# A change to a kernel

A Trainium2 kernel in raw Bass. Each change is traced through the code before it is run; then its result is given, and at the end why.

## The inputs

From the reference program:

~~~python
kernel_name = 'mk_xattn_ffn_d1_seqx_r4_ca4cc9'
~~~

The reference program's inputs, by name, type and shape:

~~~text
x: float32 [2, 512, 256]
ctx_1024: float32 [2, 1024, 256]
L0_xattn_W_Q: float32 [256, 256]
L0_xattn_b_Q: float32 [256]
L0_xattn_W_K: float32 [256, 256]
L0_xattn_b_K: float32 [256]
L0_xattn_W_V: float32 [256, 256]
L0_xattn_b_V: float32 [256]
L0_xattn_W_O: float32 [256, 256]
L0_xattn_b_O: float32 [256]
L0_ffn_router_w: float32 [8, 256]
L0_ffn_router_bias: float32 [8]
L0_ffn_sw1: float32 [256, 512]
L0_ffn_sw3: float32 [256, 512]
L0_ffn_sw2: float32 [512, 256]
L0_ffn_ew1: float32 [8, 256, 256]
L0_ffn_ew2: float32 [8, 256, 256]
~~~

## The kernel

This version passes the check below. Parts that the changes do not touch are left out, as marked.

~~~python
from contextlib import ExitStack
import concourse.bass as bass
from concourse import mybir
F32 = mybir.dt.float32
F32R = mybir.dt.float32r
BF16 = mybir.dt.bfloat16
I32 = mybir.dt.int32
ALU = mybir.AluOpType
ACT = mybir.ActivationFunctionType
AX = mybir.AxisListType
P = 128
B, S, T, D = 2, 512, 1024, 256
NH, DK = 16, 16
NE, HS = 8, 512
HT = HS // P
N = 512
KT = D // P
GH = 4
NG = B * NH // GH
HG = NH // GH
QT = S // P
KP = T // P // 2
# ... lines 23 to 31 left out
DVE_ENDS = 6
# ... lines 33 to 38 left out
NTL = EARLY + NE + 9
XW = D + 1
XV = 8
NQ = (NTL + 1) // 2
SHARED = EARLY // 2
YR = 6
# ... lines 45 to 47 left out
def xattn_ffn(nc, x, ctxT, wqT, wkT, wvT, woP, smalls, bias_rows, sw1, sw3, sw2, ew1, ew2, out):
# ... lines 49 to 60 left out
    def around_unit(n):
        todo = []
# ... lines 63 to 70 left out
        if 0 <= g < NG:
# ... lines 72 to 77 left out
            if g == DVE_ENDS and r == 12:
                todo += [("norm", g)]
        g = big - 2
        if 0 <= g < DVE_ENDS:
            if r == 5:
                todo += [("sums", g)]
# ... lines 84 to 90 stand in the diff
        if 0 <= i < 8:
            todo += [("h_part", i // 4, i % 4 // KT, i % KT)]
        r = n - (NG - 2) * UG
        if 1 <= r <= 4:
            todo += [("stats2", 0, r - 1)]
        if r == 5:
            todo += [("var2", 0)]
        if r == 9:
            todo += [("norm2", 0)]
        if r == 12:
            todo += [("xpose2", 0)]
# ... lines 102 to 108 stand in the diff
    steps = [("stats", 0), ("rstd", 0), ("split", 0), ("split", 1), ("norm1", 0), ("split", 2), ("split", 3)]
    steps += [("job", 0), ("job", 1), ("job", 2), ("mid", 0), ("mid", 1), ("mid", 2), ("job", 3), ("mid", 3)]
    steps += [("job", 4), ("mid", 4), ("split", 4), ("job", 5), ("mid", 5), ("stats", 1), ("rstd", 1)]
    steps += [("job", 6), ("mid", 6), ("job", 7), ("mid", 7), ("norm1", 1), ("job", 8), ("job", 9)]
    steps += [("split", 5), ("split", 6), ("job", 10)]
# ... lines 114 to 122 left out
    steps.append(("clear",))
    for n in range(NU + 6):
        if n < NU:
            steps.append(("unit", n, n + LEAD if n + LEAD < NU else None))
# ... lines 127 to 166 stand in the diff
            for i in range(2):
                tile_at[("score", st[1], i)] = len(tile_at)
        if st[0] == "negmax" and st[1] or st[0] == "sums" and st[1] < DVE_ENDS:
            tile_at[st] = len(tile_at)
# ... lines 171 to 184 left out
    with ExitStack() as ctx:
        def sb(name, shape, dt):
            return ctx.enter_context(nc.sbuf_tensor(name, shape, dt))
        def sem(name):
            return ctx.enter_context(nc.semaphore(name))
        psum = ctx.enter_context(nc.psum_tensor("psum", [P, 8, N], F32))
        bank = [psum[:, i, :] for i in range(8)]
        acc = bank[3]
# ... lines 193 to 195 left out
        SWH = sb("SWH", [P, NSW, 1024], F32R)
        WH = sb("WH", [P, 10, N], F32R)
        XT = sb("XT", [P, 8, N], F32R)
        PB = sb("PB", [P, PR, 2 * N], F32)
        VA = sb("VA", [P, B, 8, NH, DK + 1], F32)
# ... lines 201 to 204 left out
        RAW = sb("RAW", [P, 2, N], F32)
        TMP = sb("TMP", [P, 3, N], F32)
        RU = sb("RU", [P, N], F32R)
# ... lines 208 to 217 left out
        selr = sb("selr", [P, P], F32R)
# ... lines 219 to 232 left out
        exp_in = sb("exp_in", [P, 1], F32)
# ... lines 234 to 249 left out
        U = [TMP[:, 0, :], TMP[:, 1, :]]
        RC = TMP[:, 2, :]
# ... lines 252 to 263 left out
        ys = [va[1][:, i * N:(i + 1) * N] for i in range(4)] + [TMP[:, i, :] for i in range(2)]
        hs = [RAW[:, i, :] for i in range(2)]
        xb = [[WH[:, 2 * i + u, :] for u in range(2)] for i in range(2)]
        hb = [[WH[:, 4 + 2 * i + u, :] for u in range(2)] for i in range(2)]
# ... lines 268 to 271 left out
        before = sb("before", [P, NE, NE], F32)
# ... lines 273 to 285 left out
        qs_d = nc.dram_tensor("qs_d", (B, 2, 2, DK, 2, GH, N), F32, kind="Internal").ap()
        xs_d = nc.dram_tensor("xs_d", (NTL * P, XW), F32, kind="Internal").ap()
        ys_d = nc.dram_tensor("ys_d", (NTL * P + 2 * B * S, D), F32, kind="Internal").ap()
        ks_d = nc.dram_tensor("ks_d", (B, 2, 2, 2, DK, 2, GH, N), F32, kind="Internal").ap()
# ... lines 290 to 316 left out
        kq_full = sem("kq_full")
        kq_lo = sem("kq_lo")
# ... lines 319 to 325 stand in the diff
        exp_done = sem("exp_done")
        pv_done = sem("pv_done")
        u_ready = sem("u_ready")
# ... lines 329 to 345 left out
        h_full = sem("h_full")
# ... lines 347 to 358 left out
        x_sorted = [sem(f"x_sorted{b}") for b in range(B)]
        xs_loaded = [sem(f"xs_loaded{i}") for i in range(len(LOADS))]
# ... lines 361 to 366 stand in the diff
        x_lo = sem("x_lo")
        h_done = sem("h_done")
        gelu_done = sem("gelu_done")
        h_turned = sem("h_turned")
        h_hi = sem("h_hi")
        h_lo = sem("h_lo")
        y_done = sem("y_done")
# ... lines 374 to 388 stand in the diff
            return bqk[:, m:m + 1] if kind == "Q" else bqk[:, 2 + m:3 + m]
        @block.sync
        def _(sp):
# ... lines 392 to 401 left out
            def store_parts(c):
                kind, b, m, tb = kq_jobs[c]
# ... lines 404 to 407 left out
                dst = ks_d[b, m, :, tb] if kind == "K" else qs_d[b, m]
# ... lines 409 to 437 left out
                    sp.wait_ge(exp_done, tile_at[("negmax", g)] + 1)
# ... lines 439 to 447 left out
            def load_chunk(c):
# ... lines 449 to 453 left out
                dst = RAW[:, c % 2, :]
                if c >= 4:
                    dst = dst.rearrange("p (k n) -> p k n", k=2)
                sp.dma_start(dst, chunk_src(c)).then_inc(wraw_loaded[c % 2], 16)
# ... lines 458 to 468 left out
            def sums_out(g):
                sp.wait_ge(u_ready, g + 1)
                if g:
                    sp.wait_ge(su_recip, g)
                sp.dma_start(sums16[:, :], U[g % 2][DK::32, :]).then_inc(su_loaded, 16)
            def sums_in(g):
# ... lines 475 to 481 stand in the diff
                sp.wait_ge(xn_ready, 12 + 4 * b)
                sp.wait_ge(pv_done, 4 * HG * KP * (b + 1))
                dst = xq[b].rearrange("p (t c) -> p t c", c=XW)
                sp.dma_start(dst[:, :, 0:D], xn[:, 4 * b:4 * b + 4, :]).then_inc(x_copied[b], 16)
            def fill_xs():
                sp.wait_ge(blank_ready, 1)
                src = blank.rearrange("p (o c) -> p o c", o=1).broadcast_to([P, NTL, XW])
                sp.dma_start(xs_d.rearrange("(n p) c -> p n c", p=P), src).then_inc(xs_filled, 16)
            def load_xs(i):
# ... lines 491 to 496 left out
                if lo == XV + 10:
                    sp.wait_ge(x_lo, SHARED)
# ... lines 499 to 541 left out
        def _(pool):
# ... lines 543 to 568 left out
            def guess_rstd(n, ts):
                pool.wait_ge(var_ready, n)
                pool.tensor_tensor(rstd0[:, ts], ve[:, ts], mhalf[:, :], ALU.pow).then_inc(rstd_guess, 1)
# ... lines 572 to 588 left out
            def negated_maxima(g):
                hi, lo = nhl[:, g % 2, :, 0, :], nhl[:, g % 2, :, 1, :]
# ... lines 591 to 597 stand in the diff
                splits_done[0] += 1
                pool.wait_ge(pool_chain, splits_done[0])
                pool.tensor_tensor(lo, nv, raw(hi), ALU.subtract).then_inc(negm_ready, 1)
            pool.wait_ge(ld_small, 16)
            pool.tensor_scalar(rw[:, 0], rw_raw, 1.0, 1.0, ALU.mult, ALU.mult).then_inc(pool_chain, 1)
# ... lines 603 to 606 left out
            pool.tensor_scalar(wo_hl[0], woraw, 1.0, 1.0, ALU.mult, ALU.mult).then_inc(pool_chain, 1)
# ... lines 608 to 673 left out
                    pool.wait_ge(exp_done, tile_at[("sums", g - 2)] + 1)
# ... lines 675 to 690 left out
            def sort_x(b):
# ... lines 692 to 694 left out
                for k, rows_k in enumerate((xnf[:, 4 * b * XW:4 * (b + 1) * XW], xq[b])):
                    if k:
                        pool.wait_ge(x_copied[b], 16)
                    for t in range(4):
                        at = pos[:, b, 4 * k + t:4 * k + t + 1]
# ... lines 700 to 707 stand in the diff
            pool.wait_ge(pv_done, 4 * NG * KP)
            write_ids(xq[1], 1, 1)
            guess_rstd(4, slice(4, 8))
# ... lines 711 to 717 left out
        def _(act):
            def split_high(i):
                it = splits[i]
                if it[0] == "w":
                    act.wait_ge(ld_w[it[1]], 16)
                    act.activation(w_hl[it[1]][0], wraw[:, it[1]], ACT.Copy).then_inc(split_hi, 1)
                else:
                    act.wait_ge(ld_ctx[it[2] if it[1] == 0 else 2], 16)
                    c = 2 * it[1] + it[2]
                    act.activation(R1[:, c, :], PB[:, c, :], ACT.Copy).then_inc(split_hi, 1)
            def job(n):
                kind, b, m, tb = jobs[n]
# ... lines 730 to 737 left out
                if kind in "KQ":
# ... lines 739 to 742 left out
                    if c >= PARTS_RING:
# ... lines 744 to 748 left out
                        act.activation(parts[c % PARTS_RING][:, 0, :], bank[n % 4][:, :], ACT.Identity,
                                       bias=kq_bias(kind, m)).then_inc(job_free[n % 4], 1)
                    else:
                        act.activation(parts[c][:, 0, :], bank[n % 4][:, :], ACT.Identity,
                                       bias=kq_bias(kind, m)).then_inc(kq_hi, 1)
            def unit(n):
# ... lines 755 to 762 left out
                for i in range(2):
                    t = tile_at[("score", n, i)]
                    act.wait_ge(scores_done, t + 1)
                    act.activation(PB[:, n % PR, i * N:(i + 1) * N], bank[t % 3], ACT.Exp,
                                   scale=DK ** -0.5).then_inc(exp_done, 1)
            def hidden(p):
                tb, k = pairs[p]
# ... lines 770 to 776 stand in the diff
                if e >= 4:
                    act.wait_ge(ht_ready, e - 3)
                act.activation(PB[:, e % 4, N:], h_bank(p, 0), ACT.Silu).then_inc(g_ready, 1)
            def group(kind, q):
                w = width(q)
                if kind == "tx":
# ... lines 783 to 785 left out
                    act.activation(xb[q % 2][0][:, 0:w], bank[0][:, 0:w], ACT.Copy).then_inc(x_hi, 1)
                elif kind == "th":
# ... lines 788 to 790 left out
                    act.activation(hs[q % 2][:, 0:w], bank[1][:, 0:w], ACT.Gelu).then_inc(gelu_done, 1)
                elif kind == "tt":
                    act.wait_ge(h_turned, q + 1)
                    if q >= 2:
# ... lines 795 to 804 stand in the diff
            act.activation(KS[0][:, :, :].rearrange("p j t -> p (j t)"), one_col[:, 0:1].broadcast_to([P, GH * N]),
                           ACT.Copy).then_inc(ks_init, 1)
            for st in steps:
# ... lines 808 to 813 left out
                elif st[0] == "evac" and st[1] < DVE_ENDS:
# ... lines 815 to 821 left out
                    act.activation(U[g % 2], acc, ACT.Copy).then_inc(u_ready, 1)
                elif st[0] == "norm" and st[1] < DVE_ENDS:
                    g = st[1]
                    act.wait_ge(rc_ready, g + 1)
# ... lines 826 to 832 stand in the diff
                    act.wait_ge(scores_done, tile_at[st] + 1)
                    if g:
                        act.wait_ge(a_lo, g)
                    act.activation(RC, bank[tile_at[st] % 3], ACT.Copy).then_inc(exp_done, 1)
# ... lines 837 to 843 stand in the diff
                    act.wait_ge(scores_done, t + 1)
                    act.wait_ge(bias_loaded[(g - 1) % 2], 64 * ((g - 1) // 2 + 1))
# ... lines 846 to 852 stand in the diff
                    b = st[1]
# ... lines 854 to 861 stand in the diff
                    group(*st)
        @block.vector
        def _(dve):
# ... lines 865 to 869 left out
            def variances(b):
                ts = slice(4 * b, 4 * b + 4)
                for t in range(4 * b, 4 * b + 4):
                    last = dve.bn_aggr(mv[:, t, :], stats[:, t, :])
                link(last)
                dve.tensor_scalar(ve[:, ts], mv[:, ts, 1], EPS, None, ALU.add).then_inc(var_ready, 1)
# ... lines 876 to 895 left out
            def job(n):
                kind, b, m, tb = jobs[n]
# ... lines 898 to 946 left out
            def gates(b):
                s_, both, prod = (rt[b][:, i] for i in (2, 8, 9))
                dst = cube(b, 760, 4, NE)
# ... lines 950 to 969 left out
            def hidden(p):
                tb, k = pairs[p]
# ... lines 972 to 975 left out
                emptied, count = (h_free[p % 2], 1) if 2 <= p < HT else freed(("h", p))
                dve.tensor_tensor(gt, gt, h_bank(p, 1), ALU.mult).then_inc(emptied, 1)
                dve.wait_ge(emptied, count)
# ... lines 979 to 985 stand in the diff
                if half:
                    ring_wait(("y", tb))
                else:
                    dve.wait_ge(y_half, tb + 1)
                for t in range(2 * half, 2 * half + 2):
                    src = ring_bank(("y", tb), half)[:, (t % 2) * D:(t % 2 + 1) * D]
                    dst = x_sb[:, 4 * tb + t, :]
                    last = dve.tensor_tensor(dst, src, dst, ALU.add)
                if half:
                    last.then_inc(slot_empty(("y", tb)), 1)
                    dve.wait_ge(*freed(("y", tb)))
# ... lines 997 to 1008 left out
                dve.tensor_copy(rk, ring_bank(("rank", b))[:, 0:40]).then_inc(slot_empty(("rank", b)), 1)
# ... lines 1010 to 1021 left out
            def place_early(part):
                w = work[0]
                tiles, first, ends = spots(0)
                full, rest, key, order, tile, move, jump = (w[:, 512 + NE * i:520 + NE * i] for i in range(7))
# ... lines 1026 to 1051 left out
            def place_late(part):
                w = work[1]
                tiles, first, ends = spots(1)
                count, jump = w[:, 512:520], w[:, 520:528]
                base, grid = cube(1, 480, 4, NE), cube(1, 568, 4, NE)
                if part == 0:
                    total, rank = totals(1)
# ... lines 1059 to 1067 left out
            def experts(b):
# ... lines 1069 to 1086 left out
            def combine(b, t):
                dve.wait_ge(yk_loaded[t], 16 * (b + 1))
                dst = x_sb[:, 4 * b + t, :]
                for k in range(2):
                    last = dve.scalar_tensor_tensor(out=dst, in0=yk[:, t, k], scalar=gk[:, b, k, t:t + 1], in1=dst,
                                                    op0=ALU.mult, op1=ALU.add)
                    if k == 0:
                        link(last)
# ... lines 1095 to 1101 stand in the diff
                    hi, lo = xb[q % 2]
                    dve.tensor_tensor(lo[:, 0:w], bank[0][:, 0:w], raw(hi[:, 0:w]), ALU.subtract).then_inc(x_lo, 1)
                else:
                    dve.wait_ge(h_hi, q + 1)
# ... lines 1106 to 1118 stand in the diff
            def xt_low(i, b, src):
                dve.wait_ge(t2_hi, 2 * b + i + 1)
                return dve.tensor_tensor(xt_hl[1][:, i, b, :], src, raw(xt_hl[0][:, i, b, :]), ALU.subtract)
# ... lines 1122 to 1124 left out
            for st in steps:
                if st[0] == "mid":
                    job(st[1])
                elif st[0] == "clear":
                    dve.wait_ge(job_free[3], job_frees(3, NJ))
                    dve.memset(acc, 0.0).then_inc(acc_zero, 1)
                elif st[0] == "split" and splits[st[1]][:2] != ("c", 1):
                    split_low(st[1])
                elif st[0] == "stats":
                    dve.wait_ge(ld_x[st[1]], 16)
                    for t in range(4 * st[1], 4 * st[1] + 4):
                        last = dve.bn_stats(stats[:, t, :], x_sb[:, t, :])
# ... lines 1137 to 1142 left out
                elif st[0] == "stats2":
                    b, t = st[1:]
                    dve.wait_ge(*freed(("oproj", b)))
# ... lines 1146 to 1148 left out
                elif st[0] == "norm2":
                    b = st[1]
                    if b == 1:
                        dve.wait_ge(bias_loaded[(NG - 1) % 2], 64 * (NG // 2))
# ... lines 1153 to 1155 left out
                elif st[0] == "evac" and st[1] >= DVE_ENDS:
                    g = st[1]
                    dve.wait_ge(pv_done, 4 * (g + 1) * KP)
                    dve.wait_ge(rc_ready, g - 1)
# ... lines 1160 to 1166 stand in the diff
                    dve.scalar_tensor_tensor(out=ao[g % HG][1], in0=RC, scalar=bias, in1=raw(ao[g % HG][0]),
                                             op0=ALU.add, op1=ALU.subtract).then_inc(a_lo, 1)
                elif st[0] == "xpose2":
                    b = st[1]
                    ring_wait(st)
                    xt_low(0, b, ring_bank(st, 0))
                    xt_low(1, b, ring_bank(st, 1)).then_inc(slot_empty(st), 1)
                elif st[0] == "router":
                    route(st)
                elif st[0] == "max":
                    maxima(st[1])
                elif st[0] == "unit" and st[2] is not None:
# ... lines 1179 to 1187 stand in the diff
                    if g:
                        dve.wait_ge(su_split, g)
                    dve.reciprocal(rsum16[:, :], sums16[:, :]).then_inc(su_recip, 1)
                    if g >= DVE_ENDS:
# ... lines 1192 to 1196 left out
                elif st[0] == "oproj":
                    b = st[1]
                    dve.wait_ge(bo_added, 8)
                    ring_wait(st)
                    for i in range(2):
                        t = 4 * b + 2 * i
                        dst = x_sb[:, t:t + 2, :]
                        src = ring_bank(st, i).rearrange("p (t n) -> p t n", t=2)
                        last = dve.tensor_tensor(dst, src, dst, ALU.add)
                    last.then_inc(slot_empty(st), 1)
# ... lines 1207 to 1214 left out
                elif st[0] == "experts":
                    experts(st[1])
                elif st[0] == "gates":
# ... lines 1218 to 1224 stand in the diff
            def product(dst, a_hl, b_hl, first=True, last=True):
                for i, (u, v) in enumerate(((0, 0), (0, 1), (1, 0))):
                    r = pe.matmul(dst, a_hl[u], b_hl[v], start=first and i == 0, stop=last and i == 2)
                return r
            def job(n):
                kind, b, m, tb = jobs[n]
# ... lines 1231 to 1238 left out
                elif kind == "K":
                    pe.wait_ge(w_lo, 1)
                    pe.wait_ge(ctx_lo[b], tb + 1)
# ... lines 1242 to 1252 left out
                else:
                    pe.wait_ge(w_lo, 3)
                    pe.wait_ge(ctx_lo[b], 1 if m < 2 else 2)
                    for t in range(2):
                        c0 = (2 * m + t) % 4 * P
# ... lines 1258 to 1261 left out
            def hidden_part(p, i, kt):
                tb, k = pairs[p]
                w, c0 = SWH[:, 2 * i + kt, :], k * P
# ... lines 1265 to 1272 stand in the diff
                else:
                    pe.wait_ge(exp_done, t - 2)
            def score(n, i):
# ... lines 1276 to 1280 left out
                pe.matmul(bank[t % 3], KS[s][rows, j, kp * P:(kp + 1) * P], QS[s][rows, j, :],
                          start=True, stop=True).then_inc(scores_done, 1)
            def maxima(m, half):
                g, r = m // UG, m % UG
                s, j, qt = g % SLOTS, r // QT, r % QT
                rows = slice(half * HP, (half + 1) * HP)
                return pe.matmul(ring_bank(("max", m), half), QS[s][rows, j, qt * P:(qt + 1) * P],
                                 KS[s][rows, j, :], start=True, stop=True)
# ... lines 1289 to 1297 left out
            def load_experts(q):
                ts = tiles_of(q)
# ... lines 1300 to 1305 left out
            def group(kind, q):
                ts = tiles_of(q)
                if kind == "tx":
# ... lines 1309 to 1320 left out
                    for j, i in enumerate(ts):
                        for kt in range(KT):
                            c0 = j * D + kt * P
                            r = pe.transpose(bank[0][:, c0:c0 + P], rows_of(i, i + 1)[:, 0, kt * P:(kt + 1) * P], ident[:, :])
                    r.then_inc(x_turned, 1)
                elif kind == "th":
                    pe.wait_ge(x_lo, q + 1)
                    if q == 0:
                        pe.wait_ge(w_split, NCH)
                    else:
                        pe.wait_ge(gelu_done, q)
                    for j, i in enumerate(ts):
                        for kt in range(KT):
                            c0 = j * D + kt * P
# ... lines 1335 to 1337 left out
                elif kind == "tt":
                    pe.wait_ge(gelu_done, q + 1)
# ... lines 1340 to 1343 left out
                    for c in range(2 * len(ts)):
                        r = pe.transpose(bank[2][:, c * P:(c + 1) * P], hs[q % 2][:, c * P:(c + 1) * P], ident[:, :])
# ... lines 1346 to 1359 stand in the diff
                pe.matmul(bank[3], identb[:, :], RU[:, :].bitcast(BF16)[:, 0:N], start=True, stop=True)
            for st in steps:
                if st[0] == "job":
                    job(st[1])
                elif st[0] == "unit":
# ... lines 1365 to 1370 left out
                    if m is not None:
                        if m % UG == 0:
                            stack_wait(m // UG)
                        ring_wait(("max", m))
# ... lines 1375 to 1388 stand in the diff
                        tile_wait(tile_at[st])
# ... lines 1390 to 1396 stand in the diff
                        last = pe.matmul(o[0:2 * GH, qt * P:(qt + 1) * P],
                                         nhl[:, g % 2, qt].rearrange("p c j -> p (c j)"), identr[:, :],
                                         start=True, stop=True)
                    last.then_inc(turned, 1)
                elif st[0] == "pv":
                    q, kk, ch = st[1:]
                    cols = slice(ch * N // 2, (ch + 1) * N // 2)
                    g, kp = q // KP, q % KP
                    if kk == 0 and ch == 0:
                        pe.wait_ge(exp_done, tiles_upto(4 * q + 3))
                        if kp == 0:
                            if g:
                                pe.wait_ge(u_ready, g)
# ... lines 1410 to 1412 left out
                    for j in range(GH):
                        last = pe.matmul(acc[32 * j:32 * j + DK + 1, cols], VA[:, b, kp + KP * kk, GH * hg + j, :],
                                         PB[:, (4 * q + j) % PR, kk * N:(kk + 1) * N][:, cols],
                                         start=(kp == kk == ch == 0), stop=(kp == KP - 1 and kk == ch == 1))
                    last.then_inc(pv_done, 1)
                elif st[0] == "sums":
# ... lines 1419 to 1438 stand in the diff
                        for t in range(2):
                            t0 = (2 * i + t) * P
                            for hg in groups:
                                last = product(o[:, t * D:(t + 1) * D], [a[:, t0:t0 + P] for a in ao[hg]],
# ... lines 1443 to 1449 stand in the diff
                    ring_wait(st)
                    for i in range(2):
# ... lines 1452 to 1458 stand in the diff
                        pe.wait_ge(rw_split, 1)
                        pe.wait_ge(*freed(("xpose2", b)))
                        ring_wait(("router", b))
                    o = ring_bank(("router", b))
                    for kt in range(KT):
# ... lines 1464 to 1477 stand in the diff
                        if p < 2:
                            ring_wait(("h", p))
                            pe.wait_ge(w_split, NSW)
# ... lines 1481 to 1490 stand in the diff
                        ring_wait(("y", tb))
                        pe.wait_ge(ht_ready, HT * tb + HT)
                    o = ring_bank(("y", tb), t // 2)[:, (t % 2) * D:(t % 2 + 1) * D]
                    for i in range(HT):
                        w, c0 = SWH[:, 4 + i // 2, :], (i % 2) * D
                        r = product(o, [h[:, t * P:(t + 1) * P] for h in hid[i]],
                                    [w[:, u * N + c0:u * N + c0 + D] for u in range(2)], i == 0, i == HT - 1)
# ... lines 1498 to 1504 stand in the diff
                    pe.wait_ge(order_consts, 14)
                    pe.wait_ge(both_ready, b + 1)
                    o = ring_bank(st)
                    for t in range(4):
                        pe.matmul(o[:, t * NE:(t + 1) * NE], lower[:, :], both_b[:, t, :], start=True, stop=t == 0)
                        for i in range(t):
# ... lines 1511 to 1517 stand in the diff
    return ap.bitcast(F32)
_OUTS = [((1024, 256), 'float32')]
def kernel(**inputs):
# ... lines 1521 to 1550 left out
    for name, v in data.items():
        v = _np.ascontiguousarray(v)
        arrays[f"in_{name}_dram"] = v
        args.append(nc.dram_tensor(f"in_{name}_dram", v.shape, _mybir.dt.from_np(v.dtype), kind="ExternalInput").ap())
    args.append(nc.dram_tensor("out_0_dram", (B * S, D), F32, kind="ExternalOutput").ap())
# ... lines 1556 to 1558 left out
~~~

## The check

Each version is built for the chip and then run in the instruction-level simulator with its race detector on. The run must end, and the outputs must be finite and agree with the reference within bounds. A version can fail by a data race, a semaphore race, a deadlock, NaN or inf, wrong values, a read of memory that it has not written, or a refusal by the build. The simulator fills memory that was never written with NaN and refuses most reads of bytes that still belong to an earlier tile. The race detector takes semaphore waits and drains, with what follows from them, as order. Queue order serves between TensorE's matmuls and transposes, except in the row-tile case below; on another engine it does not order a compute instruction's write after an earlier compute instruction's read, whatever the distance. It also counts as data races, when nothing orders them, two engines on one PSUM bank and 32-partition quadrant, reads included; two matmuls from different row tiles of one tiling mode into one bank and quadrant; and two Pool instructions in which different Q7 cores both read or both write the same 16 partitions, the cores being counted from each operand's start partition. A wait on an engine's compute instruction covers its earlier compute instructions. Most reads of SBUF or PSUM bytes last written under another tensor's name are refused, padding included.

## Change 1, to the kernel above

~~~diff
--- before.py
+++ after.py
@@ -84,7 +84,7 @@
             if r == 9:
                 todo += [("norm", g)]
         if n == (HG + 1) * UG + 13:
-            todo += [("oproj_part", 0), ("oproj", 0)]
+            todo += [("oproj_part", 0, 0, HG - 1), ("oproj", 0)]
         if n == NU + 4:
             todo += [("h", 0)]
         i = n - (NG - 1) * UG - H_FIRST
@@ -102,7 +102,7 @@
         if 14 <= r <= 17:
             todo += [("logits", 0, r - 14)]
         for at, kind in ((18, ("router", 0)), (20, ("choose", 0, 0)), (20, ("choose", 0, 1)), (22, ("rank", 0)),
-                         (23, ("place", 0, 0)), (23, ("place", 0, 1)), (24, ("experts", 0)), (29, ("gates", 0))):
+                         (23, ("place", 0, 0)), (28, ("place", 0, 1)), (29, ("experts", 0)), (30, ("gates", 0))):
             if r == at:
                 todo += [kind]
         return todo
@@ -127,40 +127,53 @@
         steps += around_unit(n)
     pairs = [(tb, k) for tb in range(2) for k in range(HT)]
     later = [("h_part", i // 4, i % 4 // KT, i % KT) for i in range(8, 16)]
-    steps += later[:4] + [("h", 1)] + later[4:] + [("h", 2), ("sums", NG - 1), ("norm", NG - 1), ("oproj_part", 1)]
-    steps += [("h", 3), ("oproj", 1), ("tx", 0), ("y", 0, 0)] + [("stats2", 1, t) for t in range(4)] + [("th", 0)]
-    steps += [("var2", 1), ("tx", 1), ("y", 0, 1), ("y", 0, 2), ("norm2", 1), ("y", 0, 3), ("add_y", 0, 0)]
-    steps += [("add_y", 0, 1), ("xpose2", 1), ("tt", 0), ("th", 1), ("tx", 2), ("exp_table",)]
-    steps += [("logits", 1, t) for t in range(4)] + [("router", 1), ("ty", 0), ("tt", 1), ("choose", 1, 0), ("th", 2)]
-    steps += [("choose", 1, 1), ("tx", 3), ("rank", 1), ("place", 1, 0), ("ty", 1), ("place", 1, 1), ("h_mm", 4)]
-    steps += [("th", 3), ("tt", 2), ("experts", 1), ("h_mm", 5), ("h", 4), ("ty", 2), ("tt", 3), ("h_mm", 6), ("h", 5)]
-    steps += [("h_mm", 7), ("h", 6), ("tx", 4), ("h", 7), ("ty", 3), ("tx", 5), ("th", 4), ("gates", 1)]
+    steps += later[:4] + [("h", 1), ("h", 2), ("oproj_part", 1, 0, 2), ("sums", NG - 1), ("oproj_part", 1, 2, 3)]
+    steps += [("norm", NG - 1), ("tx", 0), ("tx_lo", 0), ("oproj", 1)] + later[4:] + [("stats2", 1, t) for t in range(4)]
+    steps += [("var2", 1), ("h", 3), ("th", 0), ("tx", 1), ("y", 0, 0), ("tt", 0), ("norm2", 1), ("tx_lo", 1)]
+    steps += [("xpose2", 1), ("tt_lo", 0), ("y", 0, 1), ("tx", 2), ("tx_lo", 2), ("add_y", 0, 0), ("exp_table",)]
+    steps += [("logits", 1, t) for t in range(4)] + [("router", 1), ("choose", 1, 0), ("th", 1), ("y", 0, 2), ("tt", 1)]
+    steps += [("choose", 1, 1), ("tt_lo", 1), ("rank", 1), ("place", 1, 0), ("ty", 0), ("place", 1, 1), ("th", 2)]
+    steps += [("tx", 3), ("tx_lo", 3), ("ty", 1), ("y", 0, 3), ("add_y", 0, 1), ("th", 3), ("tt", 2), ("tt_lo", 2)]
+    steps += [("experts", 1), ("gates", 1), ("h_mm", 4), ("h", 4), ("ty", 2), ("tt", 3), ("tt_lo", 3), ("h_mm", 5)]
+    steps += [("h", 5), ("ty", 3), ("h_mm", 6), ("h", 6), ("h_mm", 7), ("h", 7), ("gelu_table",), ("tx", 4), ("tx_lo", 4)]
+    steps += [("tx", 5), ("th", 4), ("tx_lo", 5)]
     for q in range(6, NQ + 3):
         for kind, r in (("tx", q), ("th", q - 1), ("tt", q - 2), ("ty", q - 3)):
             if SHARED <= r < NQ:
                 steps.append((kind, r))
+                if kind in ("tx", "tt"):
+                    steps.append((kind + "_lo", r))
         if 0 <= q - NQ + 1 < 4:
             steps.append(("combine", 0, q - NQ + 1))
-    steps += [("y", 1, 0), ("y", 1, 1), ("y", 1, 2), ("y", 1, 3), ("add_y", 1, 0), ("add_y", 1, 1)]
+    steps += [("y", 1, t) for t in range(4)] + [("add_y", 1, 0), ("add_y", 1, 1)]
     steps += [("combine", 1, t) for t in range(4)]
     def tiles_of(q):
         return range(2 * q, min(2 * q + 2, NTL))
     def width(q):
         return D * len(tiles_of(q))
     ring_at = {}
+    tail_slot = {("oproj", 1): 0, ("xpose2", 1): 1, ("y", 0): 0, ("router", 1): 1, ("rank", 1): 1, ("h", 4): 1,
+                 ("h", 5): 0, ("h", 6): 1, ("h", 7): 0, ("y", 1): 1}
+    used = [0, 0]
+    def take(st):
+        slot = len(ring_at) % 2
+        if st in tail_slot:
+            slot = (ring_at[("h", 0)][0] + tail_slot[st]) % 2
+        ring_at[st] = slot, used[slot]
+        used[slot] += 1
     for st in steps:
         if st[0] == "unit" and st[2] is not None:
-            ring_at[("max", st[2])] = len(ring_at)
+            take(("max", st[2]))
         if st[0] in ("max", "oproj", "xpose2", "rank") or st == ("negmax", 0) or st[0] == "h_mm":
-            ring_at[("h", st[1]) if st[0] == "h_mm" else st] = len(ring_at)
-        if st[0] == "sums" and st[1] >= DVE_ENDS:
-            ring_at[st] = len(ring_at)
+            take(("h", st[1]) if st[0] == "h_mm" else st)
+        if st[0] == "sums" and DVE_ENDS <= st[1] < NG - 1:
+            take(st)
         if st[0] == "y" and st[2] == 3:
-            ring_at[("y", st[1])] = len(ring_at)
+            take(("y", st[1]))
         if st[0] == "logits" and st[2] == 3:
-            ring_at[("router", st[1])] = len(ring_at)
+            take(("router", st[1]))
         if st[0] == "h_part" and st[1] < 2 and st[2:] == (1, 1):
-            ring_at[("h", st[1])] = len(ring_at)
+            take(("h", st[1]))
     tile_at = {}
     for st in steps:
         if st[0] == "unit":
@@ -319,7 +332,7 @@
         kq_stored = [sem(f"kq_stored{c}") for c in range(len(kq_jobs))]
         stk_loaded = [sem(f"stk_loaded{i}") for i in range(SLOTS)]
         bias_loaded = [sem(f"bias_loaded{i}") for i in range(2)]
-        ring_full = sem("ring_full")
+        ring_full = [sem(f"ring_full{i}") for i in range(2)]
         ring_empty = [sem(f"ring_empty{i}") for i in range(2)]
         negm_ready = sem("negm_ready")
         scores_done = sem("scores_done")
@@ -361,6 +374,8 @@
         ys_stored = [sem(f"ys_stored{i}") for i in range(YR)]
         yk_loaded = [sem(f"yk_loaded{i}") for i in range(4)]
         combined = sem("combined")
+        last_sums = sem("last_sums")
+        sums_read = sem("sums_read")
         y_half = sem("y_half")
         x_turned = sem("x_turned")
         x_hi = sem("x_hi")
@@ -374,15 +389,24 @@
         y_out = sem("y_out")
         block = ctx.enter_context(nc.Block())
         def ring_bank(st, i=0):
-            return bank[4 + 2 * (ring_at[st] % 2) + i]
+            return bank[4 + 2 * ring_at[st][0] + i]
         def slot_empty(st):
-            return ring_empty[ring_at[st] % 2]
+            return ring_empty[ring_at[st][0]]
         def freed(st):
-            return ring_empty[ring_at[st] % 2], ring_at[st] // 2 + 1
+            return slot_empty(st), ring_at[st][1] + 1
+        def slot_full(st):
+            return ring_full[ring_at[st][0]]
+        def filled(st):
+            return slot_full(st), ring_at[st][1] + 1
         def h_bank(p, i):
             return bank[2 * (p % 2) + i] if 2 <= p < HT else ring_bank(("h", p), i)
         def stack_count(g):
             return 16 * (3 * TERMS * (g // SLOTS + 1) + 2 * (g // SLOTS) + (2 if g % SLOTS else 0))
+        def y_pieces(q):
+            if q < NQ - 2:
+                return [(slice(0, 2 * D), q + 1, bank[3])]
+            return [(slice(j * D, (j + 1) * D), i - 2 * (NQ - 2) + NQ - 1, bank[(3, 0, 1)[i - 2 * (NQ - 2)]][:, 0:D])
+                    for j, i in enumerate(tiles_of(q))]
         def ys_count(q):
             return 16 * sum(len(tiles_of(r)) for r in range(q + 1) if r % YR == q % YR)
         def kq_bias(kind, m):
@@ -475,7 +499,7 @@
                 sp.wait_ge(su_split, g + 1)
                 if g:
                     done = ("sums", g - 1)
-                    sp.wait_ge(*((scores_done, tile_at[done] + 1) if done in tile_at else (ring_full, ring_at[done] + 1)))
+                    sp.wait_ge(*((scores_done, tile_at[done] + 1) if done in tile_at else filled(done)))
                 for i in range(2):
                     sp.dma_start(raw(RU[DK + i::32, :]), raw(rsum_hl[:, i, :])).then_inc(ru_loaded, 16)
             def copy_x(b):
@@ -591,7 +615,7 @@
                 nv = negm[:, g % 2].rearrange("p j q -> p q j")
                 pool.wait_ge(*freed(("max", UG * g + UG - 1)))
                 if g == 2:
-                    pool.wait_ge(ring_full, ring_at[("negmax", 0)] + 1)
+                    pool.wait_ge(*filled(("negmax", 0)))
                 elif g > 2:
                     pool.wait_ge(scores_done, tile_at[("negmax", g - 2)] + 1)
                 pool.tensor_scalar(hi, nv, 1.0, 1.0, ALU.mult, ALU.mult).then_inc(pool_chain, 1)
@@ -700,8 +724,9 @@
                         pool.indirect_dma_start(xs_d, bass.IndirectOffsetOnAxis(at, 0),
                                                 rows_k[:, t * XW:(t + 1) * XW], None).then_inc(x_sorted[b], 16)
             def scatter_y(q):
-                pool.wait_ge(y_out, q + 1)
                 for j, i in enumerate(tiles_of(q)):
+                    if j < len(y_pieces(q)):
+                        pool.wait_ge(y_out, y_pieces(q)[j][1])
                     pool.indirect_dma_start(ys_d, bass.IndirectOffsetOnAxis(sidx[:, i:i + 1], 0),
                                             ys[q % YR][:, j * D:(j + 1) * D], None).then_inc(ys_stored[q % YR], 16)
             sort_x(0)
@@ -770,7 +795,7 @@
                 if 2 <= p < HT:
                     act.wait_ge(h_full, p - 1)
                 else:
-                    act.wait_ge(ring_full, ring_at[("h", p)] + 1)
+                    act.wait_ge(*filled(("h", p)))
                 if p == 0:
                     act.wait_ge(pv_done, 4 * (NU // 4 - 1))
                 e = HT * tb + k
@@ -795,10 +820,11 @@
                         act.wait_ge(y_done, q - 1)
                     act.activation(hb[q % 2][0][:, 0:w], bank[2][:, 0:w], ACT.Copy).then_inc(h_hi, 1)
                 else:
-                    act.wait_ge(y_done, q + 1)
                     if q >= YR:
                         act.wait_ge(ys_stored[q % YR], ys_count(q - YR))
-                    act.activation(ys[q % YR][:, 0:w], bank[3][:, 0:w], ACT.Copy).then_inc(y_out, 1)
+                    for cols, count, src in y_pieces(q):
+                        act.wait_ge(y_done, count)
+                        act.activation(ys[q % YR][:, cols], src, ACT.Copy).then_inc(y_out, 1)
             act.wait_ge(exp_zero, 1)
             act.activation(exp_in[:, :], exp_in[:, :], ACT.Exp)
             act.wait_ge(one_sum, 1)
@@ -826,7 +852,7 @@
                     if g == 0:
                         act.wait_ge(jobs_done, NJ)
                     if g == HG:
-                        act.wait_ge(ring_full, ring_at[("oproj", 0)] + 1)
+                        act.wait_ge(*filled(("oproj", 0)))
                     act.activation(ao[g % HG][0], RC, ACT.Copy).then_inc(a_hi, 1)
                 elif st[0] == "sums" and st[1] < DVE_ENDS:
                     g = st[1]
@@ -837,7 +863,7 @@
                 elif st[0] == "negmax":
                     g = st[1]
                     if g == 0:
-                        act.wait_ge(ring_full, ring_at[st] + 1)
+                        act.wait_ge(*filled(st))
                         act.activation(nrow, ring_bank(st)[0:2 * GH, :], ACT.Copy).then_inc(slot_empty(st), 1)
                         continue
                     t = tile_at[st]
@@ -846,7 +872,7 @@
                     act.activation(nrow, bank[t % 3][0:2 * GH, :], ACT.Copy).then_inc(exp_done, 1)
                 elif st[0] == "xpose2":
                     b = st[1]
-                    act.wait_ge(ring_full, ring_at[st] + 1)
+                    act.wait_ge(*filled(st))
                     for i in range(2):
                         act.activation(xt_hl[0][:, i, b, :], ring_bank(st, i), ACT.Copy).then_inc(t2_hi, 1)
                 elif st[0] == "router":
@@ -854,8 +880,8 @@
                     act.wait_ge(rt_logits, b + 1)
                     act.activation(rt[b][:, 1], rt[b][:, 0], ACT.Exp, scale=-1.0)\
                        .then_inc(rt_exp, 1)
-                elif st[0] == "exp_table":
-                    act.activation(exp_in[:, :], exp_in[:, :], ACT.Exp)
+                elif st[0] in ("exp_table", "gelu_table"):
+                    act.activation(exp_in[:, :], exp_in[:, :], ACT.Exp if st[0] == "exp_table" else ACT.Gelu)
                 elif st[0] == "h":
                     hidden(st[1])
                 elif st[0] in ("tx", "th", "tt", "ty"):
@@ -979,7 +1005,7 @@
                 if e == 0:
                     dve.wait_ge(scores_done, ALL_TILES)
                 elif e == HT:
-                    dve.wait_ge(ring_full, ring_at[("y", 0)] + 1)
+                    dve.wait_ge(*filled(("y", 0)))
                 link(dve.tensor_copy(hi, gt))
                 dve.tensor_tensor(lo, gt, raw(hi), ALU.subtract).then_inc(ht_ready, 1)
             def add_y(tb, half):
@@ -1095,7 +1121,7 @@
                 last.then_inc(combined, 1)
             def group(kind, q):
                 w = width(q)
-                if kind == "tx":
+                if kind == "tx_lo":
                     dve.wait_ge(x_hi, q + 1)
                     i, last = tiles_of(q)[0], tiles_of(q)[-1] + 1
                     dve.tensor_tensor(sidx[:, i:last], rows_of(i, last)[:, :, D], spare[:, i:last], ALU.max)
@@ -1106,13 +1132,13 @@
                     hi, lo = hb[q % 2]
                     dve.tensor_tensor(lo[:, 0:w], bank[2][:, 0:w], raw(hi[:, 0:w]), ALU.subtract).then_inc(h_lo, 1)
             def ring_wait(st):
-                dve.wait_ge(ring_full, ring_at[st] + 1)
+                dve.wait_ge(*filled(st))
             def maxima(m):
                 g, r = m // UG, m % UG
                 if r == 0 and g >= 2:
                     dve.wait_ge(negm_ready, g - 1)
                 ring_wait(("max", m))
-                k0 = 4 + 2 * (ring_at[("max", m)] % 2)
+                k0 = 4 + 2 * ring_at[("max", m)][0]
                 dve.tensor_reduce(negm[:, g % 2, r // QT, r % QT:r % QT + 1],
                                   psum[:, k0:k0 + 2, :].rearrange("p a n -> p (a n)"), AX.X, ALU.max, negate=True)\
                    .then_inc(slot_empty(("max", m)), 1)
@@ -1160,7 +1186,7 @@
                     dve.tensor_copy(U[g % 2], acc).then_inc(u_ready, 1)
                 elif st[0] == "norm" and st[1] >= DVE_ENDS:
                     g = st[1]
-                    dve.wait_ge(*freed(("sums", g)))
+                    dve.wait_ge(*(freed(("sums", g)) if g < NG - 1 else (sums_read, 1)))
                     bias = bv_sb[:, g % HG:g % HG + 1]
                     dve.tensor_scalar(ao[g % HG][0], RC, bias, None, ALU.add).then_inc(a_hi, 1)
                     dve.wait_ge(a_hi, g + 1)
@@ -1179,9 +1205,13 @@
                     maxima(st[2])
                 elif st[0] == "sums" and st[1] >= DVE_ENDS:
                     g = st[1]
-                    ring_wait(st)
                     dve.wait_ge(a_lo, g)
-                    dve.tensor_tensor(RC, ring_bank(st), U[g % 2], ALU.mult).then_inc(slot_empty(st), 1)
+                    if g < NG - 1:
+                        ring_wait(st)
+                        dve.tensor_tensor(RC, ring_bank(st), U[g % 2], ALU.mult).then_inc(slot_empty(st), 1)
+                    else:
+                        dve.wait_ge(last_sums, 1)
+                        dve.tensor_tensor(RC, acc, U[g % 2], ALU.mult).then_inc(sums_read, 1)
                 elif st[0] == "recip":
                     g = st[1]
                     dve.wait_ge(su_loaded, 16 * (g + 1))
@@ -1218,7 +1248,7 @@
                     gates(st[1])
                 elif st[0] == "combine":
                     combine(*st[1:])
-                elif st[0] in ("tx", "tt"):
+                elif st[0] in ("tx_lo", "tt_lo"):
                     group(*st)
         @block.tensor
         def _(pe):
@@ -1265,8 +1295,8 @@
                 return product(h_bank(p, i), [w[:, u * N + c0:u * N + c0 + P] for u in range(2)],
                                [v[:, kt, tb, :] for v in xt_hl], kt == 0, kt == KT - 1)
             def ring_wait(st):
-                if ring_at[st] >= 2:
-                    pe.wait_ge(slot_empty(st), ring_at[st] // 2)
+                if ring_at[st][1]:
+                    pe.wait_ge(slot_empty(st), ring_at[st][1])
             def tile_wait(t):
                 if t < 3:
                     pe.wait_ge(job_free[t], job_frees(t, NJ))
@@ -1346,14 +1376,21 @@
                     r.then_inc(h_turned, 1)
                 else:
                     pe.wait_ge(h_lo, q + 1)
-                    if q:
+                    if q == NQ - 1:
+                        pe.wait_ge(gelu_done, NQ)
+                    elif q:
                         pe.wait_ge(y_out, q)
+                    pieces = y_pieces(q)
                     for j, i in enumerate(ts):
+                        if q == NQ - 2 and j:
+                            pe.wait_ge(x_lo, NQ)
+                        dst = pieces[j][2] if len(pieces) > 1 or q == NQ - 1 else bank[3][:, j * D:(j + 1) * D]
                         for kt in range(KT):
                             c0 = j * D + kt * P
-                            r = product(bank[3][:, j * D:(j + 1) * D], [h[:, c0:c0 + P] for h in hb[q % 2]],
+                            r = product(dst, [h[:, c0:c0 + P] for h in hb[q % 2]],
                                         weights(i, 1, kt), kt == 0, kt == KT - 1)
-                    r.then_inc(y_done, 1)
+                        if j == len(ts) - 1 or len(pieces) > 1:
+                            r.then_inc(y_done, 1)
             pe.wait_ge(consts, 2)
             pe.wait_ge(ru_zero, 1)
             for _ in range(WARM):
@@ -1375,14 +1412,14 @@
                         maxima(m, 1)
                     score(n, 1)
                     if m is not None:
-                        maxima(m, 0).then_inc(ring_full, 1)
+                        maxima(m, 0).then_inc(slot_full(("max", m)), 1)
                 elif st[0] == "max":
                     m = st[1]
                     if m % UG == 0:
                         stack_wait(m // UG)
                     ring_wait(st)
                     maxima(m, 1)
-                    maxima(m, 0).then_inc(ring_full, 1)
+                    maxima(m, 0).then_inc(slot_full(("max", m)), 1)
                 elif st[0] == "negmax":
                     g = st[1]
                     if g:
@@ -1390,7 +1427,7 @@
                         o, turned = bank[tile_at[st] % 3], scores_done
                     else:
                         ring_wait(st)
-                        o, turned = ring_bank(st), ring_full
+                        o, turned = ring_bank(st), slot_full(st)
                     pe.wait_ge(negm_ready, g + 1)
                     pe.wait_ge(consts_r, 2)
                     for qt in range(QT):
@@ -1419,20 +1456,21 @@
                     g = st[1]
                     if st in tile_at:
                         tile_wait(tile_at[st])
-                        o, filled = bank[tile_at[st] % 3], scores_done
+                        o, full = bank[tile_at[st] % 3], scores_done
+                    elif g < NG - 1:
+                        ring_wait(st)
+                        o, full = ring_bank(st), slot_full(st)
                     else:
-                        ring_wait(st)
-                        o, filled = ring_bank(st), ring_full
+                        pe.wait_ge(u_ready, NG)
+                        o, full = acc, last_sums
                     pe.wait_ge(ru_loaded, 32 * (g + 1))
-                    pe.matmul(o[:, :], selr[:, :], RU[:, :], start=True, stop=True).then_inc(filled, 1)
+                    pe.matmul(o[:, :], selr[:, :], RU[:, :], start=True, stop=True).then_inc(full, 1)
                 elif st[0] in ("oproj_part", "oproj"):
                     b = st[1]
-                    if st[0] == "oproj_part":
-                        groups = range(HG - 1)
+                    groups = range(*st[2:]) if st[0] == "oproj_part" else range(HG - 1, HG)
+                    if groups[0] == 0:
                         pe.wait_ge(pool_split, 1)
                         ring_wait(("oproj", b))
-                    else:
-                        groups = range(HG - 1, HG)
                     pe.wait_ge(a_lo, HG * b + groups[-1] + 1)
                     for i in range(2):
                         o = ring_bank(("oproj", b), i)
@@ -1443,7 +1481,7 @@
                                                [w[:, hg, :] for w in wo_hl],
                                                t == 0 and hg == 0, t == 1 and hg == HG - 1)
                     if st[0] == "oproj":
-                        last.then_inc(ring_full, 1)
+                        last.then_inc(slot_full(st), 1)
                 elif st[0] == "xpose2":
                     b = st[1]
                     pe.wait_ge(xn_ready, 8 + 4 * b + 4)
@@ -1452,7 +1490,7 @@
                         for t in range(4):
                             r = pe.transpose(ring_bank(st, i)[:, t * P:(t + 1) * P],
                                              xn[:, 4 * b + t, i * P:(i + 1) * P], ident[:, :])
-                    r.then_inc(ring_full, 1)
+                    r.then_inc(slot_full(st), 1)
                 elif st[0] == "logits":
                     b, t = st[1:]
                     if t == 0:
@@ -1464,14 +1502,14 @@
                         r = product(o[:, t * NE:(t + 1) * NE], [v[:, kt, b, t * P:(t + 1) * P] for v in xt_hl],
                                     [rw[:, u, kt, :] for u in range(2)], kt == 0, kt == KT - 1)
                     if t == 3:
-                        r.then_inc(ring_full, 1)
+                        r.then_inc(slot_full(("router", b)), 1)
                 elif st[0] == "h_mm":
                     p = st[1]
                     ring_wait(("h", p))
                     for i in range(2):
                         for kt in range(KT):
                             r = hidden_part(p, i, kt)
-                    r.then_inc(ring_full, 1)
+                    r.then_inc(slot_full(("h", p)), 1)
                 elif st[0] == "h_part":
                     p, i, kt = st[1:]
                     if (i, kt) == (0, 0):
@@ -1481,10 +1519,10 @@
                         elif p == 2:
                             pe.wait_ge(exp_done, ALL_TILES)
                         else:
-                            pe.wait_ge(u_ready, NG)
+                            pe.wait_ge(sums_read, 1)
                     last = hidden_part(p, i, kt)
                     if (i, kt) == (1, 1):
-                        last.then_inc(ring_full if p < 2 else h_full, 1)
+                        last.then_inc(slot_full(("h", p)) if p < 2 else h_full, 1)
                 elif st[0] == "y":
                     tb, t = st[1:]
                     if t == 0:
@@ -1498,7 +1536,7 @@
                     if t == 1:
                         r.then_inc(y_half, 1)
                     elif t == 3:
-                        r.then_inc(ring_full, 1)
+                        r.then_inc(slot_full(("y", tb)), 1)
                 elif st[0] == "rank":
                     b = st[1]
                     ring_wait(st)
@@ -1511,7 +1549,7 @@
                             pe.matmul(o[:, t * NE:(t + 1) * NE], ones[:, :], both_b[:, i, :], start=False, stop=i == t - 1)
                     for t in range(4):
                         r = pe.matmul(o[:, 4 * NE:5 * NE], ones[:, :], both_b[:, t, :], start=t == 0, stop=t == 3)
-                    r.then_inc(ring_full, 1)
+                    r.then_inc(slot_full(st), 1)
                 elif st[0] in ("tx", "th", "tt", "ty"):
                     group(*st)
 def raw(ap):
~~~

### Trace

1. Hunks in order.
- `oproj_part` steps gain a group range.
- Batch 0's `place`, `experts` and `gates` move to r = 28, 29, 30.
- The tail is reordered. `tx`/`tt` split into a PE/ACT step and a DVE step, `tx_lo`/`tt_lo`.
- `ring_at` becomes (slot, count in slot), with `tail_slot` fixing tail slots. `sums` of group 7 leaves the ring.
- `ring_full` becomes two semaphores, with `filled`/`slot_full` in all printed users.
- `last_sums` and `sums_read` are new; the last sums go to `acc`, bank 3.
- `y_pieces` splits the last two `ty` groups over banks 3, 0, 1; `scatter_y`, ACT and PE follow it.
- `gelu_table` is added on ACT. `h_part` of p = 3 waits on `sums_read` instead of `u_ready`.

2. Ring slots before the tail. `slot = len(ring_at) % 2` and `used[slot]` give the old parity and the old index // 2 as long as takes alternate. The removed `("sums", 7)` stood after all non-tail takes, so nothing earlier shifts.

In the tail, let A be the slot of `("h", 0)`.
- A receives oproj 1, y 0, h 5, h 7.
- B receives xpose2 1, router 1, rank 1, h 4, h 6, y 1.

Is any slot taken by another step while a multi-step fill is open? Oproj 1 opens at `oproj_part 1,0,2` and is taken at `oproj`. Between them stand `sums`, `norm` and `tx`, none a ring user. Y 0 opens at `("y", 0, 0)` and closes at `("y", 0, 3)`; between them only xpose2, router and rank take slots, all B. Logits 1 hold B with nothing else inside. The counts match the PE fill order, and `ring_wait` makes each fill wait for all earlier releases of its slot. If h 1 happened to share A, the counts would still be right, since `used` is per slot.

3. The split `ring_full`. Both semaphores are incremented by PE only, in fill order, one per fill: `max`, `negmax 0`, `sums 6`, `oproj`, `xpose2`, `logits` t = 3, `h_mm`, `h_part` p < 2, `y` t = 3, `rank`. SP for `sums_in(7)` asks `filled(("sums", 6))`, which exists because 6 ≤ 6 < 7. No printed use of the old integer form remains.

4. Last sums in bank 3. PE: `pe.wait_ge(u_ready, NG)`, then `ru_loaded` 256, then the matmul into `acc` with `last_sums`. `u_ready` 8 follows the DVE copy of `acc`, so bank 3 is no longer being read. DVE waits `a_lo` 7 before overwriting `RC`, then `last_sums`, reads `acc`, and increments `sums_read`. Norm 7 waits `(sums_read, 1)`. h 3 writes banks 2 and 3; does it overwrite bank 3 while DVE reads it? `pe.wait_ge(sums_read, 1)` precedes its first part. Bank 2 was a score bank; `exp_done` ALL_TILES was waited at p = 2 earlier on PE.

5. Oproj in three parts. `groups = range(*st[2:])`: [0, 1], then [2], then [3]. The `a_lo` waits are 6, 7, 8. The first part alone has `groups[0] == 0` and does `ring_wait`. The start flag is `t == 0 and hg == 0`, so only one start per bank. The t = 1 columns find cleared bits and overwrite, and later parts accumulate; nothing else starts in those banks between. For batch 0, `range(0, 3)` equals the old range.

6. tx 0 now comes before oproj 1 and before h 3. It writes bank 0, which h 2 used. The former a_lo 8 wait ahead of it no longer precedes it. The PE waits of `tx` (1309 to 1320) and part of `tt` (1340 to 1343) are left out, so a guard on `h_free` cannot be read there. The DVE does raise `h_free[p % 2]` for p = 2, 3. No fault can be shown from printed lines; this stays the open risk. Where `xb`'s WH tiles 0 to 3 were used before is likewise left out.

7. Cycles over the three queues.
- DVE `tx_lo 0` needs ACT tx 0 and PE tx 0, which stands after parts needing a_lo 7 only.
- DVE h 3 needs ACT h 3, after tx 0, and PE h 3 parts, after oproj 1, whose a_lo 8 comes from norm 7, earlier on DVE.
- PE y 0,0 needs `ht_ready` 4, from DVE h 3; DVE reaches it without y.
- PE th 1 needs x_lo 2: `tx_lo 1` follows norm2 1, which needs no later PE step.
- DVE `add_y 0,0` needs y 0,1, issued before tx 2.
- PE rank 1 needs both_ready 2, from choose, ahead of `tt_lo 1`.
- PE ty 1 needs h_lo 2 (`tt_lo 1`) and y_out 1 (ACT ty 0, before ACT th 2).
- PE h_mm 5 needs y 0 freed: `add_y 0,1` is earlier on DVE than h 4.
- DVE h 4 needs `filled(("y", 0))`: y 0,3 precedes h_mm 4.
- PE ty 3 needs h_lo 4, `tt_lo 3`, between h 4 and h 5; PE tt 3 precedes it.
- h_mm 6 and 7 need h 4 and h 5 freed. ACT h 5, ty 3, h 6, h 7 follow PE's order.

Every chain runs forward.

8. `y_pieces`. The fixed steps up to tx 5 and th 4, with the loop starting at tt 4, agree with SHARED = 4; XV = 8 suggests EARLY = 8, giving NTL = 25, NQ = 13, though EARLY's line is left out. q = 0: one piece, count 1, bank 3. q = 10: count 11. q = 11, tiles 22 and 23: counts 12 and 13, banks 3 and 0. q = 12, tile 24: count 14, bank 1. PE increments y_done once per piece: `j == len(ts) - 1 or len(pieces) > 1` gives 1, 2, 1. ACT's y_out keeps the same numbers. `scatter_y` waits 12 and 13 for the two halves, and j = 1 of ordinary groups is covered by j = 0's wait.

9. Are banks 0 and 1 free then? Bank 0 is last read by ACT x_hi and DVE x_lo of q = 12; `pe.wait_ge(x_lo, NQ)` is 13, and tx_lo waits x_hi first. Bank 1 is read only by Gelu; `pe.wait_ge(gelu_done, NQ)` covers it. th 12 is issued at loop q = 13, before ty 11 at 14. Bank 3 for q = 11 waits y_out 11, which is ty 10. hb reuse at tt 12 waits y_done 11, also ty 10, unaffected by the extra increments.

10. `gelu_table` rewrites `exp_in` after `exp_table`. ACT's queue alone does not order this, but ACT router raises rt_exp, DVE choose follows, PE rank waits both_ready, then ty 0 raises y_done, and ACT ty 0 waits it. The order is established, and the values stay finite. The moved batch 0 steps end at n = 126, below 134, keeping place, experts, gates order.

11. Weighing. No printed line gives a fault. The riskiest printed new access is the second half of ty 11 into bank 0, closed by `pe.wait_ge(x_lo, NQ)`. What remains is tx 0 against h 2's reads of bank 0, whose guard is not printed; a data race would be the failure if it were missing. The forecast is a pass.

Verdict before the run: it passes the check (chance of passing: 77 in 100).

### Result

The version passed the check. It also gave the right result on a Trainium2 chip.

## Why change 1 passed

A near version failed with a data race:

~~~text
PsumBankConflict: PSUM bank conflict (core 0): Activation READ(psum) and the earlier PE WRITE(psum) both use PSUM bank 3, partitions 0-31, and nothing orders them: the earlier instruction is PE instruction #1990 and engine Activation is only synchronized with PE instructions through #1984.
Prior Instruction I-6195 :  PE Matmult out=[dt.float32@psum_set+1792:[[4096, 128], [1, 256]]] in=[dt.float32r@EWT_set:R[PE_tmp_6185][[16384, 128], [1, 256]], dt.float32r@WH_set+3968:[[5120, 128], [1, 128]]] start_tensor_calc=False stop_tensor_calc=True tile_size=(128, 128) tile_position=(0, 0)  update:S[y_done]++1
[cut]
~~~

From that version to this one (the hunks that bear on the fault; 2 others are left out):

~~~diff
--- before.py
+++ after.py
@@ -407,6 +405,7 @@
         def y_pieces(q):
             if q < NQ - 2:
-                return [(slice(0, width(q)), q + 1)]
-            return [(slice(j * D, (j + 1) * D), NQ - 1 + 2 * (q - NQ + 2) + j) for j in range(len(tiles_of(q)))]
+                return [(slice(0, 2 * D), q + 1, bank[3])]
+            return [(slice(j * D, (j + 1) * D), i - 2 * (NQ - 2) + NQ - 1, bank[(3, 0, 1)[i - 2 * (NQ - 2)]][:, 0:D])
+                    for j, i in enumerate(tiles_of(q))]
         def ys_count(q):
             return 16 * sum(len(tiles_of(r)) for r in range(q + 1) if r % YR == q % YR)
@@ -824,7 +823,7 @@
                     if q >= YR:
                         act.wait_ge(ys_stored[q % YR], ys_count(q - YR))
-                    for cols, count in y_pieces(q):
+                    for cols, count, src in y_pieces(q):
                         act.wait_ge(y_done, count)
-                        act.activation(ys[q % YR][:, cols], bank[3][:, cols], ACT.Copy).then_inc(y_out, 1)
+                        act.activation(ys[q % YR][:, cols], src, ACT.Copy).then_inc(y_out, 1)
             act.wait_ge(exp_zero, 1)
             act.activation(exp_in[:, :], exp_in[:, :], ACT.Exp)
@@ -1378,12 +1377,18 @@
                 else:
                     pe.wait_ge(h_lo, q + 1)
-                    if q:
-                        pe.wait_ge(y_out, y_pieces(q - 1)[-1][1])
+                    if q == NQ - 1:
+                        pe.wait_ge(gelu_done, NQ)
+                    elif q:
+                        pe.wait_ge(y_out, q)
+                    pieces = y_pieces(q)
                     for j, i in enumerate(ts):
+                        if q == NQ - 2 and j:
+                            pe.wait_ge(x_lo, NQ)
+                        dst = pieces[j][2] if len(pieces) > 1 or q == NQ - 1 else bank[3][:, j * D:(j + 1) * D]
                         for kt in range(KT):
                             c0 = j * D + kt * P
-                            r = product(bank[3][:, j * D:(j + 1) * D], [h[:, c0:c0 + P] for h in hb[q % 2]],
+                            r = product(dst, [h[:, c0:c0 + P] for h in hb[q % 2]],
                                         weights(i, 1, kt), kt == 0, kt == KT - 1)
-                        if j == len(ts) - 1 or len(y_pieces(q)) > 1:
+                        if j == len(ts) - 1 or len(pieces) > 1:
                             r.then_inc(y_done, 1)
             pe.wait_ge(consts, 2)
~~~

The easiest place to break is the split of the last two `ty` groups. `y_pieces` lets ACT copy tile 22 as soon as its own `y_done` arrives, while PE still computes tile 23. (NQ = 13 is inferred, since EARLY's line is left out.)

In the near version both halves lay in `bank[3][:, cols]`. Its message names that pair. The PE write is at 1792 = 3·512 + 256, the second half of bank 3. ACT is synchronized only through #1984, and #1990 is six matmuls later: three matmuls per `product` call times KT = 2, exactly one piece. Different columns do not help. The PSUM page and the check forbid two engines on one bank and quadrant unordered, reads included.

Here `bank[(3, 0, 1)[i - 2 * (NQ - 2)]][:, 0:D]` gives each late piece its own bank, and ACT reads it through `src`. Bank 0 is safe through `pe.wait_ge(x_lo, NQ)`, since DVE's last subtraction follows `x_hi`. Bank 1 is safe through `pe.wait_ge(gelu_done, NQ)`. Bank 3 is safe through `pe.wait_ge(y_out, q)`, which at q = 11 asks for `ty` 10's copy. Ordinary groups keep one piece, with `y_done` only after both halves.

The trace in hindsight. The forecast was right. Steps 8 and 9 decided it: they counted the pieces (12, 13, 14) and closed banks 0, 1 and 3, though the trace never said why two halves in bank 3 would collide.

Step 9 is false in "Bank 1 is read only by Gelu": `h_bank(2, 1)` is also bank 1, read by DVE's multiply, and score tiles use it too. Those reads come earlier, so the conclusion stands. Step 1 is inexact on `place`: only `("place", 0, 1)` moves, to r = 28, while `("place", 0, 0)` stays at r = 23; nothing later rests on it.

Step 8 guessed EARLY = 8. Step 6 left tx 0's guard on bank 0 to unprinted lines; the pass settles that no race was reported there, not which line orders it. Step 10 also leaned on unprinted lines, for the links from `rt_exp` to `both_ready`.

To carry over. When one evacuation is split so that a reader starts on the first piece while TensorE still writes the next, check that the pieces lie in different PSUM banks (or at least different 32-partition quadrants), and that each newly borrowed bank has a wait that covers the other engines' last accesses to it.
